# A change to a kernel

A Trainium2 kernel in raw Bass. Each change is traced through the code before it is run; then its result is given, and at the end why.

## The inputs

From the reference program:

~~~python
kernel_name = 'mk_conv_seq_d2_conv_nchw128_9f30ec'
~~~

The reference program's inputs, by name, type and shape:

~~~text
x: float32 [4, 128, 64, 64]
L0_conv_gamma: float32 [128]
L0_conv_beta: float32 [128]
L0_conv_wq: float32 [128, 128]
L0_conv_bq: float32 [128]
L0_conv_wk: float32 [128, 128]
L0_conv_bk: float32 [128]
L0_conv_wv: float32 [128, 128]
L0_conv_bv: float32 [128]
L0_conv_wo: float32 [128, 128]
L0_conv_bo: float32 [128]
L1_conv_theta_w: float32 [64, 128]
L1_conv_theta_b: float32 [64]
L1_conv_phi_w: float32 [64, 128]
L1_conv_phi_b: float32 [64]
L1_conv_g_w: float32 [64, 128]
L1_conv_g_b: float32 [64]
L1_conv_W_w: float32 [128, 64]
L1_conv_W_b: float32 [128]
~~~

## The kernel

This version passes the check below. Parts that the changes do not touch are left out, as marked.

~~~python
from contextlib import ExitStack
import concourse.bass as bass
from concourse import mybir
F32 = mybir.dt.float32
F32R = mybir.dt.float32r
ACT = mybir.ActivationFunctionType
ALU = mybir.AluOpType
AXX = mybir.AxisListType.X
P = 128
B = 4
L = 4096
CI = 64
N = 512
QW = 1024
NQ = L // QW
NT = N // P
NG = L // N
MT = QW // P
NM = NQ * MT
SCALE = float(P) ** -0.5
EPS = 1e-6
GROUP_CHANNELS = 4
SCORES_AT = {0: 0, 2: 1, 4: 2, 5: 3}
EXP_AT = {1: 0, 3: 1, 5: 2, 6: 3}
PT_RING = 4
PV_LAG = 2
WHOLE = (0, 1)
SPLIT = (2, 3)
NW, NS = len(WHOLE), len(SPLIT)
HL_RING = 4
U_STATS = 0
U_PROJ = 1
U_Q0 = U_PROJ + NQ + 1
U_S0 = U_Q0 + 1
U_V = U_S0 + NT
U_G0 = U_V + NQ - 1
PER_G0 = NQ * NT + 1 + 3
U_PHI = U_G0 + PER_G0 * NG - NT - 1
U_TH0 = U_PHI + NQ - 1
U_G1 = U_TH0 + 2
PER_G1 = NQ * NT + 2
U_OUT = U_G1 + PER_G1 * NG
USES = U_OUT + NQ
CREDIT = 1
assert USES % 2 == 0 and PER_G0 % 2 == 0 and PER_G1 % 2 == 0
def score_use_0(q, t):
    return q * NT + t + (1 if q == NQ - 1 else 0)
PREV_S = U_G0 + score_use_0(NQ - 1, 0) - PER_G0
assert PREV_S == U_S0
U_QPROJ = (NQ - 1) * NT
def w_use(j, last):
    return (NQ - 1) * NT + j if last else NQ * NT + 1 + j
U_TH, U_G = NT, (NQ - 1) * NT + 1
U_PHI3 = U_G - 1
def use_1(u, first):
    return U_G1 + PER_G1 + u - (first and u <= U_PHI3)
def score_use_1(n, first):
    return use_1(n + (n >= NT) + (n >= (NQ - 1) * NT), first)
def build(nc, x, out, w):
    with ExitStack() as ctx:
        def sb(name, shape, dt=F32):
            return ctx.enter_context(nc.sbuf_tensor(name, shape, dt))
        def sem(name):
            return ctx.enter_context(nc.semaphore(name))
        slot = [ctx.enter_context(nc.psum_tensor(f"score_slot{i}", [P, QW], F32)) for i in range(2)]
        pair = [ctx.enter_context(nc.psum_tensor(f"bank_pair{i}", [P, QW], F32)) for i in range(2)]
# ... lines 67 to 89 left out
        zeros = sb("zeros", [P, N])
        gsb = sb("g_rows", [P, NT * CI])
        gtmp = sb("g_weighted", [P, NS * CI])
        gwh = [sb(f"g_whole{i}", [P, NW, P]) for i in range(2)]
        ident, gmat, ones = sb("ident", [P, P]), sb("gmat", [P, P]), sb("ones", [P, P])
        identr = sb("identr", [P, P], F32R)
        wq, wqs, wk, wv, wo, wvo = [sb(n + "_sb", [P, P]) for n in ("wq", "wqs", "wk", "wv", "wo", "wvo")]
        wth, wph, wout = [sb(n, [P, P]) for n in ("wth_sb", "wph_sb", "wout_sb")]
        wg = sb("wg_sb", [P, CI])
        vec = sb("vec", [P, 16])
        gamma, beta, bq, bk, bv, bo, bth, bph, bout = [vec[:, i:i + 1] for i in range(9)]
        qb, kb, vb, zero, eps = [vec[:, i:i + 1] for i in range(9, 14)]
        gbrow, gbb = sb("gbrow_sb", [1, CI]), sb("gbb", [P, CI])
        bst, mv = sb("bst", [P, NG, 6]), sb("mv", [P, 2])
        gn = sb("gn", [P, 8])
        dmean, e2, std, rstd, gmean, gain = [gn[:, i:i + 1] for i in range(6)]
        st0 = sb("st0", [P, 8 * 16])
        nm_first, z_first = st0[:, 0:NT], st0[:, NT:2 * NT]
        nmg = st0[:, 16:32].rearrange("p (q t) -> p q t", q=NQ)
        zg = st0[:, 32:48].rearrange("p (q t) -> p q t", q=NQ)
        nmin, zsum, zrec = st0[:, 8:12], st0[:, 12:16], st0[:, 48:52]
        diff, efac = st0[:, 64:80], st0[:, 80:96]
        ez, wgt = st0[:, 96:112], st0[:, 112:128]
        whr = sb("w_hi", [P, 16], F32R)
        wlr = sb("w_lo", [P, 16], F32R)
        st1 = sb("st1", [P, 8 * 16])
        nm1 = st1[:, 0:16].rearrange("p (q t) -> p q t", q=NQ)
        z1 = st1[:, 16:32].rearrange("p (q t) -> p q t", q=NQ)
        nmin1, zsum1, zrec1 = st1[:, 32:36], st1[:, 36:40], st1[:, 40:44]
        diff1, efac1, ez1, wgt1 = [st1[:, 48 + 16 * i:64 + 16 * i] for i in range(4)]
        def qt(a):
            return a.rearrange("p (q t) -> p q t", q=NQ)
        def tq(a):
            return a.rearrange("p q t -> p t q")
        s_wl = sem("weights_loaded")
        s_const, s_setup_pe, s_setup = sem("constants"), sem("setup_products"), sem("setup_done")
        s_full = [sem(f"slot_full{i}") for i in range(2)]
        s_free = [sem(f"slot_free{i}") for i in range(2)]
        s_x = [sem(f"x_loaded{i}") for i in range(NQ)]
        s_bs, s_mv, s_gm, s_dm, s_e2, s_std, s_rstd, s_gain = [
            sem(n) for n in ("chunk_stats", "channel_stats", "group_mean", "mean_offset", "second_moment",
                             "std", "rstd", "gain")]
        s_xcopy, s_xn = sem("x_copied"), sem("x_normalised")
        s_ph = sem("projection_hi")
        s_qhi = sem("q_hi")
        s_max, s_cp = sem("max0"), sem("first_quarter_stats")
        s_t = [sem(f"transposed{i}") for i in range(2)]
        s_hi = sem("pt_hi")
        s_lo = [sem(f"pt_lo{i}") for i in range(2)]
        s_pv = [sem(f"pv_done{i}") for i in range(PT_RING)]
        s_oev = [sem(f"sum_evacuated{i}") for i in range(2)]
        s_mn, s_df, s_e, s_ez, s_zs, s_zr, s_w, s_wh, s_wlo = [
            sem(n) for n in ("nmin0", "diff0", "efac0", "ez0", "zsum0", "zrec0", "wgt0", "w_hi0", "w_lo0")]
        s_wb = sem("weights_broadcast")
        s_pr, s_h1, s_h2, s_x1 = sem("weighted"), sem("half_sum"), sem("quarter_sum"), sem("x1_group")
        s_phi = sem("phi_hi")
        s_thh, s_th, s_xs, s_gs = sem("theta_hi"), sem("theta_staged"), sem("x_staged"), sem("g_rows_ready")
        s_az = sem("acc_zeroed")
        s_max1, s_hi1, s_lo1 = sem("max1"), sem("p1_hi"), sem("p1_lo")
        s_mn1, s_df1, s_e1, s_ez1, s_zs1, s_zr1, s_w1 = [
            sem(n) for n in ("nmin1", "diff1", "efac1", "ez1", "zsum1", "zrec1", "wgt1")]
        s_gw, s_gt, s_gh, s_g = sem("g_whole_ready"), sem("g_weighted"), sem("g_hi"), sem("g_ready")
        s_pvs = [sem(f"pv1_split{i}") for i in range(HL_RING)]
        s_pvf = sem("pv1_whole")
        s_acc = [sem(f"acc_added{i}") for i in range(2)]
        s_out = sem("stored")
        class Groups:
            def __init__(self, eng, b, g, groups):
                self.eng, self.made = eng, {}
                self.run, self.off = (b * groups, g) if isinstance(g, int) else (b * groups + g, 0)
            def __call__(self, k, n):
                if k not in self.made:
                    self.made[k] = self.eng.snap(self.run * k)
                return self.made[k] + (self.off * k + n)
        class Uses:
            def __init__(self, eng, b, g=0, per=0):
                fixed = isinstance(g, int)
                run = b * (USES // 2) if fixed else b * (USES // 2) + g * (per // 2)
                self.base = run if isinstance(run, int) else eng.snap(run)
                self.off = g * (per // 2) if fixed else 0
            def before(self, u):
                return self.base + (CREDIT + self.off + u // 2)
            def done(self, u):
                return self.base + (self.off + u // 2 + 1)
        def wait_full(eng, uses, u):
            eng.wait_ge(s_full[u % 2], uses.done(u))
        def wait_given_up(eng, uses, u):
            eng.wait_ge(s_free[u % 2], uses.before(u) + 1)
        def pool_copy(dst, src, n):
            return nc.gpsimd.tensor_tensor(dst, src, n, ALU.add)
        block = ctx.enter_context(nc.Block())
        @block.sync
        def _(sp):
            for s in (*s_free, *s_lo, *s_oev, *s_pv, *s_t, *s_pvs, *s_acc, s_pr, s_h1, s_h2):
                sp.sem_inc(s, CREDIT)
            sp.sem_inc(s_out, 16 * CREDIT)
            for dst, src in w:
                tile = {"wq": wq, "wk": wk, "wv": wv, "wo": wo, "wg": wg, "gbrow": gbrow, "gamma": gamma,
                        "beta": beta, "bq": bq, "bk": bk, "bv": bv, "bo": bo, "bout": bout,
                        "wth0": wth[:, 0:CI], "wth1": wth[:, CI:P], "wph0": wph[:, 0:CI], "wph1": wph[:, CI:P],
                        "wout0": wout[0:CI, :], "wout1": wout[CI:P, :],
                        "bth0": vec[0:CI, 6:7], "bth1": vec[CI:P, 6:7],
                        "bph0": vec[0:CI, 7:8], "bph1": vec[CI:P, 7:8]}[dst]
                sp.dma_start(tile[:, :] if hasattr(tile, "name") else tile, src).then_inc(s_wl, 16)
            def load(b):
                for c in range(NQ):
                    sp.dma_start(xc[:, c * QW:(c + 1) * QW], x[b, :, c * QW:(c + 1) * QW]).then_inc(s_x[c], 16)
            def store(b):
                uses = Uses(sp, b)
                for c in range(NQ):
                    wait_given_up(sp, uses, U_OUT + c)
                    sp.dma_start(out[b, :, c * QW:(c + 1) * QW], xr[:, c * QW:(c + 1) * QW]).then_inc(s_out, 16)
            load(0)
            with sp.Fori(0, B - 1) as b:
                sp.wait_ge(s_pvs[NS - 1], b * (NG * NQ * NS // HL_RING) + (NG - 1) * (NQ * NS // HL_RING) + 1 + CREDIT)
                load(b + 1)
                store(b)
            store(B - 1)
            sp.wait_ge(s_out, 16 * (NQ * B + CREDIT))
        @block.tensor
        def _(pe):
# ... lines 211 to 215 left out
            mm(pair[1][:, 1:2], wk[:, :], beta, start=True, stop=True)
            mm(pair[1][:, 2:2 + CI], ones[0:1, :], gbrow[:, :], start=True, stop=True).then_inc(s_setup_pe, 1)
            pe.wait_ge(s_setup, 1)
            mm(pair[0][:, N:N + 1], wvo[:, :], beta, start=True, stop=False)
            mm(pair[0][:, N:N + 1], wo[:, :], bv, start=False, stop=True).then_inc(s_setup_pe, 1)
            pe.wait_ge(s_setup, 2)
            def scores_0(uses, u, q, t):
                pe.wait_ge(s_free[u % 2], uses.before(u))
                s = slot[u % 2]
                for a, kk, first, last in ((qh, kh, True, False), (qh, kl, False, False), (ql, kh, False, True)):
                    for c in range(2):
                        ins = mm(s[:, c * N:(c + 1) * N], a[:, t * P:(t + 1) * P],
                                 kk[:, q * QW + c * N:q * QW + (c + 1) * N], start=first, stop=last)
                ins.then_inc(s_full[u % 2], 1)
            def qproj(uses, u, cols):
                pe.wait_ge(s_free[u % 2], uses.before(u))
                mm(slot[u % 2][:, 0:N], wqs[:, :], cols, start=True, stop=True).then_inc(s_full[u % 2], 1)
            def group_0(b, g, last):
                uses = Uses(pe, b, g, PER_G0)
                gi = Groups(pe, b, g, NG)
                def transpose(n):
                    if n % MT == 0:
                        u = U_G0 + score_use_0(n // MT - 1, 0) if n else PREV_S
                        wait_given_up(pe, uses, u + NT - 2)
                        wait_given_up(pe, uses, u + NT - 1)
                    pe.wait_ge(s_lo[n % 2], gi(NM // 2, CREDIT + n // 2))
                    for t in range(NT):
                        ins = pe.transpose(t_bank[n % 2][:, t * P:(t + 1) * P],
                                           p0[(n // MT) % 2][:, t, (n % MT) * P:(n % MT + 1) * P], ident[:, :])
                    ins.then_inc(s_t[n % 2], 1)
                def pv(n):
                    q, j = n // MT, n % MT
                    if j == 0:
                        pe.wait_ge(s_oev[q % 2], gi(2, CREDIT + q // 2))
                    pe.wait_ge(s_lo[n % 2], gi(NM // 2, CREDIT + n // 2 + 1))
                    ob, c = o_bank[q % 2], slice(n * P, (n + 1) * P)
                    mm(ob, vh[:, c], pth[n % PT_RING], start=(j == 0), stop=False)
                    mm(ob, vl[:, c], pth[n % PT_RING], start=False, stop=False)
                    mm(ob, vh[:, c], ptl[n % PT_RING], start=False, stop=(j == MT - 1)).then_inc(
                        s_pv[n % PT_RING], 1)
                def weights(j):
                    u = U_G0 + w_use(j, last)
                    if j == 0:
                        pe.wait_ge(s_wlo, gi(1, 1))
                    pe.wait_ge(s_free[u % 2], uses.before(u))
                    for i, q in enumerate(((0, 1), (2,), (3,))[j]):
                        for t in range(NT):
                            dst = slot[u % 2][:, i * N + t * P:i * N + (t + 1) * P]
                            k = q * NT + t
                            mm(dst, whr[:, k:k + 1].broadcast_to([P, P]), identr[:, :], start=True, stop=False)
                            ins = mm(dst, wlr[:, k:k + 1].broadcast_to([P, P]), identr[:, :], start=False, stop=True)
                    ins.then_inc(s_full[u % 2], 1)
                for n in range(NM):
                    q, j = n // MT, n % MT
                    transpose(n)
                    if j in SCORES_AT and not (last and q == NQ - 1):
                        t = SCORES_AT[j]
                        if q == NQ - 1 and t == 0:
                            wait_given_up(pe, uses, U_G0 + U_QPROJ)
                        scores_0(uses, U_G0 + score_use_0(q, t), (q + 1) % NQ, t)
                    if q == NQ - 2 and j == 6 and not last:
                        qproj(uses, U_G0 + U_QPROJ, xc[:, bass.ts(g + 1, N)])
                    if q == NQ - 1 and j >= 6:
                        weights(j - 6)
                    if n >= PV_LAG:
# ... lines 281 to 283 left out
                pv(NM - 1)
            def iteration_1(b, g, has_pv, has_scores):
                first_run = not has_pv
                uses = Uses(pe, b, g, PER_G1)
                gi = Groups(pe, b, g, NG)
                def scores(n):
                    q, t = n // NT, n % NT
                    u = score_use_1(n, first_run)
                    if q == 0 and has_pv:
                        pe.wait_ge(s_th, gi(NT, t + 1))
                    if n == 0 and not has_pv:
                        wait_given_up(pe, Uses(pe, b), U_TH0)
                    pe.wait_ge(s_free[u % 2], uses.before(u))
                    for ph, first in ((phh, True), (phl, False)):
                        for c in range(2):
                            ins = mm(slot[u % 2][:, c * N:(c + 1) * N], th[:, t * P:(t + 1) * P],
                                     ph[:, q * QW + c * N:q * QW + (c + 1) * N], start=first, stop=not first)
                    ins.then_inc(s_full[u % 2], 1)
                def theta():
                    u = use_1(U_TH, first_run)
                    pe.wait_ge(s_free[u % 2], uses.before(u))
                    mm(slot[u % 2][:, 0:N], wth[:, :], xr[:, bass.ds(g * N + 2 * N, N)],
                       start=True, stop=True).then_inc(s_full[u % 2], 1)
                def grows():
                    u = use_1(U_G, first_run)
                    pe.wait_ge(s_xs, gi(1, 2))
                    pe.wait_ge(s_free[u % 2], uses.before(u))
                    for t in range(NT):
                        ins = mm(slot[u % 2][:, t * CI:(t + 1) * CI], xs[:, t * P:(t + 1) * P], wg[:, :],
                                 start=True, stop=True)
                    ins.then_inc(s_full[u % 2], 1)
                def pv(n):
# ... lines 316 to 325 left out
                    else:
                        m = q * NS + t - NW
                        if t == NW:
                            pe.wait_ge(s_g, gi(NQ, q + 1))
                        pe.wait_ge(s_lo1, gi(NQ * NS, m + 1))
                        for part in (hlh, hll):
                            for c in range(2):
# ... lines 333 to 336 left out
                for q in range(NQ):
# ... lines 338 to 343 left out
                    for what in order:
                        if what == "P":
                            pv(first + np_)
                            np_ += 1
# ... lines 348 to 350 left out
                        if (q, ns) == (NQ - 1, 0):
                            if not has_pv:
                                phi(b, g, NQ - 1)
                            grows()
                        scores(first + ns)
                        ns += 1
                    if not has_scores and q > 0:
                        project_out(b, q - 1)
            def phi(b, g, c):
                uses = Uses(pe, b, g, PER_G1)
                u = U_PHI + c if c < NQ - 1 else use_1(U_PHI3, False)
                pe.wait_ge(s_x1, b * NG + (c + 1) * (QW // N))
                pe.wait_ge(s_free[u % 2], uses.before(u))
                for i in range(2):
                    ins = mm(slot[u % 2][:, i * N:(i + 1) * N], wph[:, :],
                             xr[:, c * QW + i * N:c * QW + (i + 1) * N], start=True, stop=True)
                ins.then_inc(s_full[u % 2], 1)
            def project_out(b, c):
                uses = Uses(pe, b)
                u = U_OUT + c
                pe.wait_ge(s_acc[c % 2], b * (NG * 2) + (NG - 1) * 2 + c // 2 + 1 + CREDIT)
                pe.wait_ge(s_free[u % 2], uses.before(u))
                for i in range(2):
                    ins = mm(slot[u % 2][:, i * N:(i + 1) * N], wout[:, :],
                             acc[:, c * QW + i * N:c * QW + (i + 1) * N], start=True, stop=True)
                ins.then_inc(s_full[u % 2], 1)
# ... lines 377 to 384 left out
                def project(u, c, is_k):
                    pe.wait_ge(s_xn, b * NQ + c + 1)
                    pe.wait_ge(s_free[u % 2], uses.before(u))
                    if is_k:
                        for i in range(2):
                            ins = mm(slot[u % 2][:, i * N:(i + 1) * N], wk[:, :],
                                     xc[:, c * QW + i * N:c * QW + (i + 1) * N], start=True, stop=True)
                    else:
                        for i in range(MT):
                            ins = mm(slot[u % 2][:, i * P:(i + 1) * P], xc[:, c * QW + i * P:c * QW + (i + 1) * P],
                                     wvo[:, :], start=True, stop=True)
                    ins.then_inc(s_full[u % 2], 1)
# ... lines 397 to 419 left out
        def _(act):
            def exp0(uses, u, t, nm, z, dst):
                act.activation(dst, slot[u % 2][:, :], ACT.Exp, bias=nm, accum_out=z).then_inc(s_free[u % 2], 1)
            def group_0(b, g, last):
                uses = Uses(act, b, g, PER_G0)
                gi = Groups(act, b, g, NG)
                def hi(n):
                    act.wait_ge(s_t[n % 2], gi(NM // 2, CREDIT + n // 2 + 1))
                    act.wait_ge(s_pv[n % PT_RING], gi(NM // PT_RING, CREDIT + n // PT_RING))
                    act.activation(pth[n % PT_RING], t_bank[n % 2], ACT.Copy).then_inc(s_hi, 1)
                def sum_out(q):
                    n = q * MT + MT - 1
                    act.wait_ge(s_h1, gi(1, CREDIT + 0))
                    act.wait_ge(s_pv[n % PT_RING], gi(NM // PT_RING, CREDIT + n // PT_RING + 1))
                    act.activation(osb[:, q * N:(q + 1) * N], o_bank[q % 2], ACT.Copy).then_inc(s_oev[q % 2], 1)
                def weights_out(j):
                    u = U_G0 + w_use(j, last)
                    wait_full(act, uses, u)
                    act.wait_ge(s_h2, gi(1, CREDIT + 0))
                    n0, n1 = ((0, 2), (2, 3), (3, 4))[j]
                    act.activation(wb[:, n0 * N:n1 * N], slot[u % 2][:, 0:(n1 - n0) * N], ACT.Copy).then_inc(
                        s_free[u % 2], 1)
                for n in range(NM):
                    q, j = n // MT, n % MT
                    hi(n)
                    if q == NQ - 2 and j == 6 and not last:
                        wait_full(act, uses, U_G0 + U_QPROJ)
                        act.activation(qh, slot[(U_G0 + U_QPROJ) % 2][:, 0:N], ACT.Identity, bias=qb).then_inc(
                            s_qhi, 1)
                    if j in EXP_AT and not (last and q == NQ - 1):
                        t = EXP_AT[j]
                        u = U_G0 + score_use_0(q, t)
# ... lines 452 to 456 left out
                        else:
                            exp0(uses, u, t, nmg[:, q + 1, t:t + 1], zg[:, q + 1, t:t + 1], p0[(q + 1) % 2][:, t, :])
                    if q == NQ - 1 and j == 2:
                        act.wait_ge(s_df, gi(1, 1))
                        act.activation(efac, diff, ACT.Exp).then_inc(s_e, 1)
                    if j == PV_LAG + 1 and q > 0:
                        sum_out(q - 1)
                weights_out(0)
# ... lines 465 to 467 left out
            def iteration_1(b, g, has_pv, has_scores):
                first_run = not has_pv
                uses = Uses(act, b, g, PER_G1)
                gi = Groups(act, b, g, NG)
                def hi(n):
                    q, t = n // NT, n % NT
                    if t in SPLIT:
                        m = q * NS + t - NW
                        act.wait_ge(s_pvs[m % HL_RING], gi(NQ * NS // HL_RING, CREDIT + m // HL_RING))
                        act.activation(hlh[m % HL_RING], f[:, q, t, :], ACT.Copy).then_inc(s_hi1, 1)
                def theta_hi():
                    u = use_1(U_TH, first_run)
                    wait_full(act, uses, u)
                    if has_pv:
                        act.wait_ge(s_th, gi(NT, NT))
                    act.activation(tn, slot[u % 2][:, 0:N], ACT.Identity, bias=bth).then_inc(s_thh, 1)
                def exp1(n):
                    q, t = n // NT, n % NT
                    u = score_use_1(n, first_run)
                    act.wait_ge(s_max1, gi(NQ * NT, NQ * NT + n + 1))
                    if has_pv and t in WHOLE:
                        act.wait_ge(s_pvf, gi(NQ * NW, q * NW + t + 1))
                    elif has_pv:
                        act.wait_ge(s_lo1, gi(NQ * NS, q * NS + t - NW + 1))
                    act.activation(f[:, q, t, :], slot[u % 2][:, :], ACT.Exp, bias=nm1[:, q, t:t + 1],
                                   accum_out=z1[:, q, t:t + 1]).then_inc(s_free[u % 2], 1)
                if has_pv:
                    hi(NW)
                for q in range(NQ):
                    n = q * NT
                    if has_pv:
                        hi(n + NW + 1)
                    if has_scores:
                        if q == 1:
                            theta_hi()
                        if q == NQ - 1 and not has_pv:
                            phi_hi(b, g, q)
                        exp1(n)
                        exp1(n + 1)
                    if has_pv and q < NQ - 1:
                        hi(n + NT + NW)
                    if has_scores:
                        exp1(n + 2)
                        exp1(n + 3)
                if has_scores:
                    act.wait_ge(s_df1, gi(1, 2))
                    act.activation(efac1, diff1, ACT.Exp).then_inc(s_e1, 1)
            def phi_hi(b, g, c):
                uses = Uses(act, b, g, PER_G1)
                u = U_PHI + c if c < NQ - 1 else use_1(U_PHI3, False)
                wait_full(act, uses, u)
                act.activation(phh[:, c * QW:(c + 1) * QW], slot[u % 2][:, :], ACT.Identity,
                               bias=bph).then_inc(s_phi, 1)
            act.wait_ge(s_setup, 2)
            with act.Fori(0, B) as b:
                uses = Uses(act, b)
                act.wait_ge(s_out, b * (16 * NQ) + 16 * CREDIT)
                for c in range(NQ):
                    act.wait_ge(s_x[c], b * 16 + 16)
                    act.activation(xr[:, c * QW:(c + 1) * QW], xc[:, c * QW:(c + 1) * QW], ACT.Identity,
                                   bias=vb).then_inc(s_xcopy, 1)
                wait_full(act, uses, U_STATS)
                act.activation(std, slot[U_STATS % 2][:, N:N + 1], ACT.Sqrt, bias=eps).then_inc(s_std, 1)
                def high(u, dst, bias):
                    wait_full(act, uses, u)
                    act.activation(dst, slot[u % 2][:, :], ACT.Identity, bias=bias).then_inc(s_ph, 1)
# ... lines 534 to 555 left out
        def _(dve):
            def minus(dst, src, bias, high):
                return dve.scalar_tensor_tensor(out=dst, in0=src, scalar=bias, in1=high.bitcast(F32),
                                                op0=ALU.add, op1=ALU.subtract)
            dve.memset(zero, 0.0)
            dve.memset(eps, EPS)
# ... lines 562 to 564 left out
            dve.wait_ge(s_wl, 16 * len(w))
            dve.tensor_scalar(wqs[:, :], wq[:, :], SCALE, None, ALU.mult)
            dve.wait_ge(s_setup_pe, 1)
            dve.tensor_copy(wvo[:, :], pair[0][:, 0:P]).then_inc(s_setup, 1)
            dve.tensor_scalar(qb, pair[1][:, 0:1], bq, SCALE, ALU.add, ALU.mult)
            dve.tensor_tensor(kb, pair[1][:, 1:2], bk, ALU.add)
            dve.tensor_copy(gbb[:, :], pair[1][:, 2:2 + CI])
            dve.wait_ge(s_setup_pe, 2)
            dve.tensor_tensor(vb, pair[0][:, N:N + 1], bo, ALU.add).then_inc(s_setup, 1)
            def softmax_weights(i, nm, z, nmn, df, e, ezt, zs, zr, wt, s):
                s_mn_, s_df_, s_e_, s_ez_, s_zs_, s_zr_, s_w_ = s
                if df is not None:
                    dve.tensor_reduce(nmn, tq(nm), AXX, ALU.min).then_inc(s_mn_, 1)
                    dve.wait_ge(s_mn_, i(1, 1))
                    dve.tensor_tensor(qt(df), nmn.unsqueeze(1).broadcast_to([P, NQ, NT]), nm,
                                      ALU.subtract).then_inc(s_df_, 1)
                if e is not None:
                    dve.wait_ge(s_e_, i(1, 1))
                    dve.tensor_tensor(qt(ezt), qt(e), z, ALU.mult).then_inc(s_ez_, 1)
                    dve.wait_ge(s_ez_, i(1, 1))
                    dve.tensor_reduce(zs, tq(qt(ezt)), AXX, ALU.add).then_inc(s_zs_, 1)
                    dve.wait_ge(s_zs_, i(1, 1))
                    dve.reciprocal(zr, zs).then_inc(s_zr_, 1)
                    dve.wait_ge(s_zr_, i(1, 1))
                    dve.tensor_tensor(qt(wt), qt(e), zr.unsqueeze(1).broadcast_to([P, NQ, NT]),
                                      ALU.mult).then_inc(s_w_, 1)
            def group_0(b, g, last):
                uses = Uses(dve, b, g, PER_G0)
                gi = Groups(dve, b, g, NG)
                chain = (s_mn, s_df, s_e, s_ez, s_zs, s_zr, s_w)
                def lo(n):
                    dve.wait_ge(s_hi, gi(NM, n + 1))
                    dve.tensor_tensor(ptl[n % PT_RING], t_bank[n % 2], pth[n % PT_RING].bitcast(F32),
                                      ALU.subtract).then_inc(s_lo[n % 2], 1)
                for n in range(NM):
                    q, j = n // MT, n % MT
                    lo(n)
                    if q == NQ - 2 and j == 6 and not last:
                        dve.wait_ge(s_qhi, gi(1, 2))
                        u = U_G0 + U_QPROJ
                        minus(ql, slot[u % 2][:, 0:N], qb, qh).then_inc(s_free[u % 2], 1)
                    if j in SCORES_AT and not (last and q == NQ - 1):
                        t = SCORES_AT[j]
                        u = U_G0 + score_use_0(q, t)
                        wait_full(dve, uses, u)
                        dst = nm_first[:, t:t + 1] if q == NQ - 1 else nmg[:, q + 1, t:t + 1]
                        dve.tensor_reduce(dst, slot[u % 2][:, :], AXX, ALU.max, negate=True).then_inc(s_max, 1)
                    if q == 0 and j == 1:
                        wait_given_up(dve, uses, PREV_S + NT - 2)
                        wait_given_up(dve, uses, PREV_S + NT - 1)
                        dve.tensor_copy(nmg[:, 0, :], nm_first).then_inc(s_cp, 1)
                        dve.tensor_copy(zg[:, 0, :], z_first).then_inc(s_cp, 1)
                    if q == NQ - 1 and j == 1:
                        u = U_G0 + score_use_0(NQ - 2, NT - 1)
                        wait_given_up(dve, uses, u - 1)
                        wait_given_up(dve, uses, u)
                        dve.wait_ge(s_cp, gi(2, 2))
                        softmax_weights(gi, nmg, zg, nmin, diff, None, None, None, None, None, chain)
                    if q == NQ - 1 and j == 3:
                        softmax_weights(gi, None, zg, None, None, efac, ez, zsum, zrec, wgt, chain)
                        dve.wait_ge(s_w, gi(1, 1))
                        dve.wait_ge(s_pr, gi(1, CREDIT + 0))
                        dve.tensor_copy(whr[:, :], wgt).then_inc(s_wh, 1)
                        dve.wait_ge(s_wh, gi(1, 1))
                        dve.tensor_tensor(wlr[:, :], wgt, whr[:, :].bitcast(F32), ALU.subtract).then_inc(s_wlo, 1)
            def iteration_1(b, g, has_pv, has_scores):
                first_run = not has_pv
                uses = Uses(dve, b, g, PER_G1)
                gi, gth = Groups(dve, b, g, NG), Groups(dve, b, g, NG + 1)
                nxt = Groups(dve, b, g + 1, NG)
                def add_sum(q):
                    m = q * NS + NS - 1
                    dve.wait_ge(s_pvs[m % HL_RING], gi(NQ * NS // HL_RING, CREDIT + m // HL_RING + 1))
                    dve.wait_ge(s_acc[q % 2], gi(2, CREDIT + q // 2))
                    dve.tensor_tensor(acc[:, q * QW:(q + 1) * QW], pair[q % 2][:, :], acc[:, q * QW:(q + 1) * QW],
                                      ALU.add).then_inc(s_acc[q % 2], 1)
                def lo(n):
                    q, t = n // NT, n % NT
                    m = q * NS + t - NW
                    dve.wait_ge(s_hi1, gi(NQ * NS, m + 1))
                    dve.tensor_tensor(hll[m % HL_RING], f[:, q, t, :], hlh[m % HL_RING].bitcast(F32),
                                      ALU.subtract).then_inc(s_lo1, 1)
                def maximum(n):
                    u = score_use_1(n, first_run)
                    wait_full(dve, uses, u)
                    dve.tensor_reduce(nm1[:, n // NT, n % NT:n % NT + 1], slot[u % 2][:, :], AXX, ALU.max,
                                      negate=True).then_inc(s_max1, 1)
                def theta_lo():
                    u = use_1(U_TH, first_run)
                    dve.wait_ge(s_thh, gth(1, 3))
                    minus(tn[CI:P, :], slot[u % 2][CI:P, 0:N], bth[CI:P, :], tn[CI:P, :]).then_inc(s_free[u % 2], 1)
                def g_rows():
                    u = use_1(U_G, first_run)
                    wait_full(dve, uses, u)
                    if has_pv:
                        dve.wait_ge(s_g, gi(NQ, NQ))
                    dve.tensor_tensor(gsb[:, :].rearrange("p (t c) -> p t c", t=NT),
                                      slot[u % 2][:, 0:NT * CI].rearrange("p (t c) -> p t c", t=NT),
                                      gbb[:, :].unsqueeze(1).broadcast_to([P, NT, CI]),
                                      ALU.add).then_inc(s_free[u % 2], 1)
                for q in range(NQ):
                    n = q * NT
                    if has_pv:
                        lo(n + NW)
                    if has_scores:
                        if q == 1:
                            theta_lo()
                        if q == NQ - 1:
                            if not has_pv:
                                phi_lo(b, g, q)
                            g_rows()
                        maximum(n)
                    if has_pv:
                        lo(n + NW + 1)
                    if has_scores:
                        maximum(n + 1)
                    if has_pv and q > 0:
                        add_sum(q - 1)
                        if not has_scores and q > 1:
                            final_sum(b, q - 2)
                    if has_scores:
                        maximum(n + 2)
                        maximum(n + 3)
                if has_scores:
                    for v in (2, 3):
                        wait_given_up(dve, uses, score_use_1((NQ - 1) * NT + v, first_run))
                    softmax_weights(nxt, nm1, z1, nmin1, diff1, efac1, ez1, zsum1, zrec1, wgt1,
                                    (s_mn1, s_df1, s_e1, s_ez1, s_zs1, s_zr1, s_w1))
                if has_pv:
                    add_sum(NQ - 1)
            def phi_lo(b, g, c):
                uses = Uses(dve, b, g, PER_G1)
                u = U_PHI + c if c < NQ - 1 else use_1(U_PHI3, False)
                cols = slice(c * QW, (c + 1) * QW)
                dve.wait_ge(s_phi, b * NQ + c + 1)
                minus(phl[:, cols], slot[u % 2][:, :], bph, phh[:, cols]).then_inc(s_free[u % 2], 1)
            def final_sum(b, c):
                uses = Uses(dve, b)
                u = U_OUT + c
                wait_full(dve, uses, u)
                cols = xr[:, c * QW:(c + 1) * QW]
                dve.scalar_tensor_tensor(out=cols, in0=slot[u % 2][:, :], scalar=bout, in1=cols,
                                         op0=ALU.add, op1=ALU.add).then_inc(s_free[u % 2], 1)
            dve.wait_ge(s_setup, 2)
            with dve.Fori(0, B) as b:
                uses = Uses(dve, b)
                for c in range(NG):
                    if c % 2 == 0:
# ... lines 713 to 719 left out
                dve.wait_ge(s_mv, b + 1)
                dve.tensor_tensor(dmean, mv[:, 0:1], slot[u % 2][:, 0:1], ALU.subtract).then_inc(s_dm, 1)
                dve.wait_ge(s_dm, b + 1)
                dve.scalar_tensor_tensor(out=e2, in0=dmean, scalar=dmean, in1=mv[:, 1:2], op0=ALU.mult,
                                         op1=ALU.add).then_inc(s_e2, 1)
                dve.wait_ge(s_std, b + 1)
                dve.reciprocal(rstd, std).then_inc(s_rstd, 1)
                dve.tensor_copy(gmean, slot[u % 2][:, 0:1]).then_inc(s_free[u % 2], 1)
                dve.wait_ge(s_rstd, b + 1)
                dve.tensor_tensor(gain, rstd, gamma, ALU.mult).then_inc(s_gain, 1)
                dve.wait_ge(s_gain, b + 1)
                wait_given_up(dve, uses, u)
                for c in range(NQ):
                    dve.wait_ge(s_xcopy, b * NQ + c + 1)
                    cols = xc[:, c * QW:(c + 1) * QW]
                    dve.tensor_scalar(cols, cols, gmean, gain, ALU.subtract, ALU.mult).then_inc(s_xn, 1)
                def low(u, j, src, dst, bias):
                    dve.wait_ge(s_ph, b * (2 * NQ) + j + 1)
                    minus(dst, slot[u % 2][:, :], bias, src).then_inc(s_free[u % 2], 1)
# ... lines 739 to 743 left out
                for t in range(NT):
                    wait_full(dve, uses, U_S0 + t)
                    dve.tensor_reduce(nm_first[:, t:t + 1], slot[(U_S0 + t) % 2][:, :], AXX, ALU.max,
                                      negate=True).then_inc(s_max, 1)
                for c in range(1, NQ):
                    low(U_V + c - 1, NQ + c, vh[:, c * QW:(c + 1) * QW], vl[:, c * QW:(c + 1) * QW], zero)
                with dve.Fori(0, NG - 1) as g:
                    group_0(b, g, False)
                group_0(b, NG - 1, True)
                for c in range(NQ - 1):
                    phi_lo(b, 0, c)
                dve.wait_ge(s_thh, b * (NG + 1) + 1)
                minus(th[CI:P, :], slot[U_TH0 % 2][CI:P, 0:N], bth[CI:P, :], th[CI:P, :]).then_inc(
                    s_free[U_TH0 % 2], 1)
                dve.wait_ge(s_az, b + 1)
                iteration_1(b, -1, False, True)
                with dve.Fori(0, NG - 1) as g:
                    iteration_1(b, g, True, True)
                iteration_1(b, NG - 1, True, False)
                for c in (NQ - 2, NQ - 1):
                    final_sum(b, c)
        @block.gpsimd
        def _(pool):
            pool.memset(ident[:, :], 0.0).then_inc(s_const, 1)
            pool.memset(gmat[:, :], 1.0 / GROUP_CHANNELS)
            pool.memset(ones[:, :], 1.0)
            pool.memset(zeros[:, :], 0.0)
            for i in range(2):
                pool.memset(gwh[i][:, :, :], 0.0)
            blocks = gmat[:, :].rearrange("p (a c) -> p a c", c=GROUP_CHANNELS)
            pool.drain().then_inc(s_const, 1)
            pool.wait_ge(s_const, 3)
            pool.affine_select(out=ident[:, :], in_=ident[:, :], compare_op=ALU.not_equal, fill=1.0, base=0,
                               pattern=[[-1, P]], channel_multiplier=1)
            pool.affine_select(out=blocks, in_=blocks, compare_op=ALU.is_ge, fill=0.0, base=0,
                               pattern=[[-GROUP_CHANNELS, P // GROUP_CHANNELS], [0, GROUP_CHANNELS]],
                               channel_multiplier=1).then_inc(s_gt, 1)
            pool.wait_ge(s_gt, 1)
            pool.affine_select(out=blocks, in_=blocks, compare_op=ALU.is_ge, fill=0.0, base=GROUP_CHANNELS - 1,
                               pattern=[[GROUP_CHANNELS, P // GROUP_CHANNELS], [0, GROUP_CHANNELS]],
                               channel_multiplier=-1).then_inc(s_const, 1)
            def group_0(b, g, last):
# ... lines 786 to 789 left out
                for i in range(2):
                    pool.wait_ge(s_oev[i], gi(2, CREDIT + 2))
                pool.tensor_tensor(osb, osb, wb, ALU.mult).then_inc(s_pr, 1)
                pool.wait_ge(s_pr, gi(1, CREDIT + 1))
                pool.tensor_tensor(wb[:, 0:QW], osb[:, 0:QW], osb[:, QW:2 * QW], ALU.add).then_inc(s_h1, 1)
                pool.wait_ge(s_h1, gi(1, CREDIT + 1))
                pool.tensor_tensor(xs[:, :], wb[:, 0:N], wb[:, N:2 * N], ALU.add).then_inc(s_h2, 1)
                pool.wait_ge(s_h2, gi(1, CREDIT + 1))
                cols = xr[:, bass.ts(g, N)] if not last else xr[:, g * N:(g + 1) * N]
                pool.tensor_tensor(cols, cols, xs[:, :], ALU.add).then_inc(s_x1, 1)
            def iteration_1(b, g, has_pv, has_scores):
                first_run = not has_pv
                uses = Uses(pool, b, g, PER_G1)
                gi = Groups(pool, b, g, NG)
                rows = gsb[:, :].rearrange("p (t c) -> p t c", t=NT)
                part = gtmp[:, :].rearrange("p (t c) -> p t c", t=NS)
                for q in range(NQ):
                    if has_pv:
                        if q == 0:
                            pool.wait_ge(s_w1, gi(1, 1))
                        pool.wait_ge(s_acc[q % 2], gi(2, CREDIT + q // 2))
                        pool.tensor_tensor(gwh[q % 2][:, :, 0:CI], rows[:, 0:NW, :],
                                           wgt1[:, q * NT:q * NT + NW].unsqueeze(2).broadcast_to([P, NW, CI]),
                                           ALU.mult).then_inc(s_gw, 1)
                        pool.tensor_tensor(part, rows[:, NW:NT, :],
                                           wgt1[:, q * NT + NW:(q + 1) * NT].unsqueeze(2).broadcast_to([P, NS, CI]),
                                           ALU.mult).then_inc(s_gt, 1)
                        pool.wait_ge(s_gt, gi(NQ, q + 2))
                        pool_copy(ghl[q % 2][:, 0:NS, 0:CI], part,
                                  zeros[:, 0:NS * CI].rearrange("p (t c) -> p t c", t=NS)).then_inc(s_gh, 1)
                        pool.wait_ge(s_gh, gi(NQ, q + 1))
                        pool.tensor_tensor(ghl[q % 2][:, 0:NS, CI:P], part, ghl[q % 2][:, 0:NS, 0:CI].bitcast(F32),
                                           ALU.subtract).then_inc(s_g, 1)
                        pool.wait_ge(s_g, gi(NQ, q + 1))
                    if has_scores and q == 1:
                        if has_pv:
                            wait_given_up(pool, uses, use_1(U_G, False) - PER_G1)
                        else:
                            pool.wait_ge(s_x1, b * NG + NG)
                        pool_copy(xs[:, :], xr[:, bass.ds(g * N + N, N)], zeros[:, :]).then_inc(s_xs, 1)
                    if has_scores and q == NQ - 1:
                        wait_given_up(pool, uses, use_1(U_TH, first_run))
                        for t in range(NT):
                            u = score_use_1(q * NT + t, first_run)
                            pool.wait_ge(s_full[u % 2], uses.done(u))
                            pool_copy(th[:, t * P:(t + 1) * P], tn[:, t * P:(t + 1) * P].bitcast(F32),
                                      zeros[:, 0:P]).then_inc(s_th, 1)
            pool.wait_ge(s_setup, 2)
            with pool.Fori(0, B) as b:
                uses = Uses(pool, b)
                with pool.Fori(0, NG - 1) as g:
                    group_0(b, g, False)
                zeros8 = zeros[:, :].unsqueeze(1).broadcast_to([P, NG, N])
                pool_copy(acc[:, :].rearrange("p (a n) -> p a n", a=NG), zeros8, zeros8).then_inc(s_az, 1)
                group_0(b, NG - 1, True)
# ... lines 845 to 848 left out
def kernel(**inputs):
# ... lines 850 to 854 left out
    def given(name, a):
        a = np.ascontiguousarray(a)
        arrays[name] = a
        return nc.dram_tensor(name, a.shape, F32, kind="ExternalInput").ap()
    def col(a):
        return np.asarray(a).reshape(-1, 1)
# ... lines 861 to 877 left out
    out = nc.dram_tensor("out_0", (B, P, 64, 64), F32, kind="ExternalOutput").ap()
# ... lines 879 to 882 left out
~~~

## The check

Each version is built for the chip and then run in the instruction-level simulator with its race detector on. The run must end, and the outputs must be finite and agree with the reference within bounds. A version can fail by a data race, a semaphore race, a deadlock, NaN or inf, wrong values, a read of memory that it has not written, or a refusal by the build. The simulator fills memory that was never written with NaN and refuses most reads of bytes that still belong to an earlier tile.

## Change 1, to the kernel above

~~~diff
--- before.py
+++ after.py
@@ -26,8 +26,11 @@
 PV_LAG = 2
 WHOLE = (0, 1)
 SPLIT = (2, 3)
+HALVES = (slice(0, 2), slice(2, 4))
 NW, NS = len(WHOLE), len(SPLIT)
 HL_RING = 4
+DVE_ORDER = ("M0 L2 M1 L3 M2 M3".split(), "L2 T0 M0 L3 M1 A0 M2 M3".split(), "L2 M0 L3 M1 A1 M2 M3".split(),
+             "L2 G0 M0 L3 M1 D0 A2 M2 R0 M3 W0 D1 A3 R1 W1".split())
 U_STATS = 0
 U_PROJ = 1
 U_Q0 = U_PROJ + NQ + 1
@@ -116,7 +119,8 @@
         nm1 = st1[:, 0:16].rearrange("p (q t) -> p q t", q=NQ)
         z1 = st1[:, 16:32].rearrange("p (q t) -> p q t", q=NQ)
         nmin1, zsum1, zrec1 = st1[:, 32:36], st1[:, 36:40], st1[:, 40:44]
-        diff1, efac1, ez1, wgt1 = [st1[:, 48 + 16 * i:64 + 16 * i] for i in range(4)]
+        diff1, efac1, ez1, wgt1 = [st1[:, 48 + 16 * i:64 + 16 * i].rearrange("p (q t) -> p q t", q=NQ)
+                                   for i in range(4)]
         def qt(a):
             return a.rearrange("p (q t) -> p q t", q=NQ)
         def tq(a):
@@ -147,7 +151,8 @@
         s_az = sem("acc_zeroed")
         s_max1, s_hi1, s_lo1 = sem("max1"), sem("p1_hi"), sem("p1_lo")
         s_mn1, s_df1, s_e1, s_ez1, s_zs1, s_zr1, s_w1 = [
-            sem(n) for n in ("nmin1", "diff1", "efac1", "ez1", "zsum1", "zrec1", "wgt1")]
+            [sem(f"{n}_{half}") for half in ("whole", "split")]
+            for n in ("nmin1", "diff1", "efac1", "ez1", "zsum1", "zrec1", "wgt1")]
         s_gw, s_gt, s_gh, s_g = sem("g_whole_ready"), sem("g_weighted"), sem("g_hi"), sem("g_ready")
         s_pvs = [sem(f"pv1_split{i}") for i in range(HL_RING)]
         s_pvf = sem("pv1_whole")
@@ -491,6 +496,9 @@
                         act.wait_ge(s_lo1, gi(NQ * NS, q * NS + t - NW + 1))
                     act.activation(f[:, q, t, :], slot[u % 2][:, :], ACT.Exp, bias=nm1[:, q, t:t + 1],
                                    accum_out=z1[:, q, t:t + 1]).then_inc(s_free[u % 2], 1)
+                def efac(h):
+                    act.wait_ge(s_df1[h], gi(1, 2))
+                    act.activation(efac1[:, :, HALVES[h]], diff1[:, :, HALVES[h]], ACT.Exp).then_inc(s_e1[h], 1)
                 if has_pv:
                     hi(NW)
                 for q in range(NQ):
@@ -506,12 +514,13 @@
                         exp1(n + 1)
                     if has_pv and q < NQ - 1:
                         hi(n + NT + NW)
+                    if has_scores and q == NQ - 1:
+                        efac(0)
                     if has_scores:
                         exp1(n + 2)
                         exp1(n + 3)
                 if has_scores:
-                    act.wait_ge(s_df1, gi(1, 2))
-                    act.activation(efac1, diff1, ACT.Exp).then_inc(s_e1, 1)
+                    efac(1)
             def phi_hi(b, g, c):
                 uses = Uses(act, b, g, PER_G1)
                 u = U_PHI + c if c < NQ - 1 else use_1(U_PHI3, False)
@@ -662,36 +671,48 @@
                                       slot[u % 2][:, 0:NT * CI].rearrange("p (t c) -> p t c", t=NT),
                                       gbb[:, :].unsqueeze(1).broadcast_to([P, NT, CI]),
                                       ALU.add).then_inc(s_free[u % 2], 1)
+                def offsets(h):
+                    c = HALVES[h]
+                    dve.tensor_reduce(nmin1[:, c], nm1[:, :, c].rearrange("p q t -> p t q"), AXX, ALU.min).then_inc(
+                        s_mn1[h], 1)
+                    dve.wait_ge(s_mn1[h], nxt(1, 1))
+                    dve.tensor_tensor(diff1[:, :, c], nmin1[:, c].unsqueeze(1).broadcast_to([P, NQ, 2]), nm1[:, :, c],
+                                      ALU.subtract).then_inc(s_df1[h], 1)
+                def row_sums(h):
+                    c = HALVES[h]
+                    for t in range(c.start, c.stop):
+                        wait_given_up(dve, uses, score_use_1((NQ - 1) * NT + t, first_run))
+                    dve.wait_ge(s_e1[h], nxt(1, 1))
+                    dve.tensor_tensor(ez1[:, :, c], efac1[:, :, c], z1[:, :, c], ALU.mult).then_inc(s_ez1[h], 1)
+                    dve.wait_ge(s_ez1[h], nxt(1, 1))
+                    dve.tensor_reduce(zsum1[:, c], ez1[:, :, c].rearrange("p q t -> p t q"), AXX, ALU.add).then_inc(
+                        s_zs1[h], 1)
+                def weights_1(h):
+                    c = HALVES[h]
+                    dve.wait_ge(s_zs1[h], nxt(1, 1))
+                    dve.reciprocal(zrec1[:, c], zsum1[:, c]).then_inc(s_zr1[h], 1)
+                    dve.wait_ge(s_zr1[h], nxt(1, 1))
+                    dve.tensor_tensor(wgt1[:, :, c], efac1[:, :, c], zrec1[:, c].unsqueeze(1).broadcast_to([P, NQ, 2]),
+                                      ALU.mult).then_inc(s_w1[h], 1)
                 for q in range(NQ):
-                    n = q * NT
-                    if has_pv:
-                        lo(n + NW)
-                    if has_scores:
-                        if q == 1:
+                    for what in DVE_ORDER[q]:
+                        kind, i = what[0], q * NT + int(what[1])
+                        if kind == "L" and has_pv:
+                            lo(i)
+                        if kind == "M" and has_scores:
+                            maximum(i)
+                        if kind == "A" and has_pv:
+                            add_sum(int(what[1]))
+                            if not has_scores and int(what[1]) > 0:
+                                final_sum(b, int(what[1]) - 1)
+                        if kind == "T" and has_scores:
                             theta_lo()
-                        if q == NQ - 1:
+                        if kind == "G" and has_scores:
                             if not has_pv:
                                 phi_lo(b, g, q)
                             g_rows()
-                        maximum(n)
-                    if has_pv:
-                        lo(n + NW + 1)
-                    if has_scores:
-                        maximum(n + 1)
-                    if has_pv and q > 0:
-                        add_sum(q - 1)
-                        if not has_scores and q > 1:
-                            final_sum(b, q - 2)
-                    if has_scores:
-                        maximum(n + 2)
-                        maximum(n + 3)
-                if has_scores:
-                    for v in (2, 3):
-                        wait_given_up(dve, uses, score_use_1((NQ - 1) * NT + v, first_run))
-                    softmax_weights(nxt, nm1, z1, nmin1, diff1, efac1, ez1, zsum1, zrec1, wgt1,
-                                    (s_mn1, s_df1, s_e1, s_ez1, s_zs1, s_zr1, s_w1))
-                if has_pv:
-                    add_sum(NQ - 1)
+                        if has_scores and kind in "DRW":
+                            {"D": offsets, "R": row_sums, "W": weights_1}[kind](int(what[1]))
             def phi_lo(b, g, c):
                 uses = Uses(dve, b, g, PER_G1)
                 u = U_PHI + c if c < NQ - 1 else use_1(U_PHI3, False)
@@ -760,8 +781,7 @@
                 with dve.Fori(0, NG - 1) as g:
                     iteration_1(b, g, True, True)
                 iteration_1(b, NG - 1, True, False)
-                for c in (NQ - 2, NQ - 1):
-                    final_sum(b, c)
+                final_sum(b, NQ - 1)
         @block.gpsimd
         def _(pool):
             pool.memset(ident[:, :], 0.0).then_inc(s_const, 1)
@@ -806,13 +826,15 @@
                 for q in range(NQ):
                     if has_pv:
                         if q == 0:
-                            pool.wait_ge(s_w1, gi(1, 1))
+                            pool.wait_ge(s_w1[0], gi(1, 1))
                         pool.wait_ge(s_acc[q % 2], gi(2, CREDIT + q // 2))
                         pool.tensor_tensor(gwh[q % 2][:, :, 0:CI], rows[:, 0:NW, :],
-                                           wgt1[:, q * NT:q * NT + NW].unsqueeze(2).broadcast_to([P, NW, CI]),
+                                           wgt1[:, q, HALVES[0]].unsqueeze(2).broadcast_to([P, NW, CI]),
                                            ALU.mult).then_inc(s_gw, 1)
+                        if q == 0:
+                            pool.wait_ge(s_w1[1], gi(1, 1))
                         pool.tensor_tensor(part, rows[:, NW:NT, :],
-                                           wgt1[:, q * NT + NW:(q + 1) * NT].unsqueeze(2).broadcast_to([P, NS, CI]),
+                                           wgt1[:, q, HALVES[1]].unsqueeze(2).broadcast_to([P, NS, CI]),
                                            ALU.mult).then_inc(s_gt, 1)
                         pool.wait_ge(s_gt, gi(NQ, q + 2))
                         pool_copy(ghl[q % 2][:, 0:NS, 0:CI], part,
~~~

### Trace

1. The diff in order.
- Constants: `HALVES` and the four-entry table `DVE_ORDER`.
- `st1`: `diff1, efac1, ez1, wgt1` become `[P, NQ, NT]` views of the same 16-column slices.
- Semaphores: seven single names become lists of two (`whole`, `split`).
- ScalarE: a local `efac(h)`; `efac(0)` runs before `exp1(14)` and `efac(1)` at the end.
- VectorE: `softmax_weights` in iteration 1 becomes `offsets`, `row_sums` and `weights_1` per half, and the order comes from the table. The last loop shrinks to `final_sum(b, NQ - 1)`.
- GpSimd: waits on `s_w1[0]`, then `s_w1[1]`, and slices `wgt1[:, q, HALVES[...]]`.

2. Are there enough semaphores? The printed list comes to 79 before and 86 after, below the 256 of the Trainium skill's overview. No SBUF is added. This closes.

3. Are the views right? `wgt1[:, q, 0:2]` names columns 4q and 4q+1, the same as the old `q * NT:q * NT + NW`. `HALVES[1]` gives 4q+2 and 4q+3. In `offsets(0)`, `nm1[:, :, c].rearrange("p q t -> p t q")` is `[P, 2, 4]`, reduced over q into `[P, 2]`. The broadcast of `nmin1[:, c]` is `[P, 4, 2]` and matches `diff1[:, :, c]`. All are SBUF operands starting at partition 0. The local name `efac` hides the outer tile only inside ScalarE's `iteration_1`; `group_0` still sees the tile. This closes.

4. Do the counts agree? With b=0, g=-1, `nxt` is group 0, so `nxt(1, 1)` is 1. ScalarE has `gi(1, 2)` with g=-1, which is -1+2 = 1. GpSimd at g=0 waits `gi(1, 1)` = 1. For a middle trip g=3, `nxt(1, 1)` = 5, ScalarE 3+2 = 5, and GpSimd at g=4 waits 5. The last scoring trip g=6 gives 8, and GpSimd at g=7 waits 8. For b=1, g=-1: 8-1+2 = 9. Each new semaphore has one incrementing instruction per group. This closes.

5. Does the order deadlock? In quarter 3 VectorE does `L2 G0 M0 L3 M1 D0 A2 M2 R0 M3 W0 D1 A3 R1 W1`. ScalarE does `exp1(12)`, `exp1(13)`, `efac(0)`, `exp1(14)`, `exp1(15)`, `efac(1)`.
`efac(0)` needs D0, which needs nothing beyond M1. R0 needs the exps of 12 and 13 and `efac(0)`, all ahead of `exp1(14)`. M3 needs the scores of 15, whose slot is the one `exp1(13)` or its neighbouring use released. `efac(1)` needs D1, and R1 needs `efac(1)`. A3 needs the split product m=7, whose low part L3 was issued earlier. TensorE's exact `order` is among the omitted lines, so that part stays partly open, but no printed cycle appears.

6. Are the final sums kept? In the run without scores, A1 brings `final_sum(0)`, A2 brings 1, A3 brings 2, and the tail brings 3. The old sequence was add 1, final 0, add 2, final 1, add 3, final 2, final 3. It is the same.

7. Can W0 overwrite `wgt1` while GpSimd still reads the old group's weights? G0 is in front of W0 in quarter 3, and `g_rows` has `dve.wait_ge(s_g, gi(NQ, NQ))`. That increment is the last of GpSimd's weight products for q=3, after its `s_gt` product was waited for. The earlier `gwh` product precedes it on each core's own partitions. This closes.

8. Can `efac1`, `diff1` or `z1` be overwritten too early? The next group's `efac(0)` waits for the next `s_df1[0]`, issued after W1. The next `exp1` needs `s_max1` from the next M0, also after W1. The next D0 rewrites `diff1` after R0 and R1 have waited for the ScalarE reads through `s_e1`. This closes.

9. Who orders the reads of `nm1`? Before the change, VectorE waited for both `wait_given_up` calls of v = 2 and 3. Those exps had waited for `s_max1` up to n=15, so every maximum had completed before `softmax_weights` read `nm1`. That wait pair is removed from this place. The replacement waits are in `row_sums`, not in `offsets`.

10. Take M1 then D0 in quarter 3. `maximum(13)` runs
`dve.tensor_reduce(nm1[:, n // NT, n % NT:n % NT + 1], ...)`, writing column `nm1[:, 3, 1]`, then increments `s_max1`. The very next VectorE instruction is
`dve.tensor_reduce(nmin1[:, c], nm1[:, :, c]..., ALU.min)` with c = 0:2, which reads `nm1[:, 3, 0]` and `nm1[:, 3, 1]`. VectorE waits for no `s_max1` value and no `s_free` of uses 12 or 13 between them. The wait inside `maximum(13)` is on `s_full`, which precedes the write. `dve.wait_ge(s_mn1[h], ...)` comes only after the reading reduce.
Does queue order suffice? The Trainium skill on VectorE says the DRAIN does not make a same-engine read-after-write safe: with no semaphore between, a `[P,1]` statistic from `tensor_reduce` used by the next op as its scalar is read stale. Here it is a tensor input instead of a scalar, but the page's second case, a `tensor_copy` of the tail just written, covers that. The hazard is present on every trip, first with g=-1 of image 0.

11. M3 then D1: does the same hold? W0 lies between. Its reciprocal is issued after M3 on a strict FIFO engine, and W0 waits for `s_zr1[0]` before D1. That separates `nm1[:, 3, 3]` from its reader. `weights_1` waits for `s_zs1[h]` and `s_zr1[h]`, and `row_sums` for `s_ez1[h]`, so those chains are ordered.

12. Weighing: counts, shapes, write-after-read pairs and the order of the queues hold as far as printed. The unordered pair is M1's write of `nm1[:, 3, 1]` against D0's read, certain in the code on every schedule. The forecast is that the race detector reports it at the first `iteration_1(b, -1, False, True)`, before any output is compared.

Verdict before the run: it fails with a data race (chance of passing: 10 in 100).

### Result

The version failed with a data race.

~~~text
RaceCondition: Single-core race (core 0)
READ(st1) without proper synchronization with prior op WRITE(st1) which is DVE instruction #529, but this READ is only synchronized with DVE instructions through #528.
Prior Instruction I-3248 : DVE TensorReduce wait:S[slot_full0]>=R[DVE_tmp_3245] out=[dt.float32@st1_set+12:[[128, 128], [1, 1]]] in=[dt.float32@score_slot0_set:[[1024, 128], [1, 1024]]] op=AluOpType.max axis=AxisListType.X negate=True  update:S[max1]++1
Current Instruction I-3251 : DVE TensorReduce out=[dt.float32@st1_set+32:[[128, 128], [1, 2]]] in=[dt.float32@st1_set:[[128, 128], [1, 2], [4, 4]]] op=AluOpType.min axis=AxisListType.X  update:S[nmin1_whole]++1
~~~

## Trying a fix

Step 10 found this fault. Prior DVE instruction #529 is `maximum(13)`, writing `st1_set+12` before `S[max1]++1`; the current TensorReduce reads `nm1` into `st1_set+32`, synchronised only through #528. The repair makes `offsets` wait for `s_max1` through its half's last maximum.

~~~diff
--- before.py
+++ after.py
@@ -674,4 +674,5 @@
                 def offsets(h):
                     c = HALVES[h]
+                    dve.wait_ge(s_max1, nxt(NQ * NT, (NQ - 1) * NT + c.stop))
                     dve.tensor_reduce(nmin1[:, c], nm1[:, :, c].rearrange("p q t -> p t q"), AXX, ALU.min).then_inc(
                         s_mn1[h], 1)
~~~

At g=-1 of image 0 the waits ask for 14 and 16, exactly the maxima already issued before D0 and D1; each later group adds 16. No wait can therefore need a later VectorE instruction, and later increments are ordered after it. The new risks are one more snapped value on VectorE and a second fault hidden behind the first, perhaps in the interleaved halves or in TensorE's left-out order. Neither shows in the printed code, so passing is likely. Chance of passing: 84 in 100.

The patched version passed the check.

The check passed; the patched version was not run on a chip. The try's "`maximum(13)`, writing `st1_set+12`" is false: +12 is column 12, written by `maximum(12)`. The patch cures both writes all the same, since target 14 counts M0 and M1. Target 16 adds nothing that W0's wait on `s_zr1[0]` had not ordered. D0 gives up only its start before M1 completes; the table and halves stay.

## Why change 1 failed

Two writes, not one, are unordered before D0. `offsets(0)` reads `nm1[:, :, 0:2]`, so it takes column 12 from M0 (n=12) as well as column 13 from M1. The reported writer is M0, whose write the trace does not name as unordered: column 12 is `nm1[:, 3, 0]`, and its score use is even, hence slot 0, while M1's is on slot 1.

The old code was protected by `wait_given_up` for v = 2 and 3: those exps had waited for `s_max1` through n=15. The change left such waits only in `row_sums`, after the reduce.

The deciding rule is in the Trainium skill on VectorE: the DRAIN does not make a same-engine read-after-write safe. One intervening op removed the stale read there, so column 12 is likely safe on a chip, but column 13 has none. A stale finite minimum mostly cancels in `efac1`/`zsum1`; unwritten bytes on the first trip need not.

The trace in hindsight. The forecast was right, decided by steps 9 and 10: the removed waits, then M1 directly followed by D0. Step 12 is false in "The unordered pair is M1's write of `nm1[:, 3, 1]`", expected to be what the detector reports: M0's write is unordered too, and the message names that one. Recounted and standing: 79 and 86 semaphores, targets 1, 5, 8 and 9, and the order of the final sums. Step 11 stands: D1 was already ordered. Step 7 leaves out that `g_rows` waits on `s_g` only under `has_pv`; on trip g=-1 of a later image it is the `s_pvs` wait of the last `add_sum(3)`, behind TensorE's own wait on `s_g`, that keeps W0 after GpSimd's reads, with the increment of `s_pvs` among the left-out lines. Step 5 rested partly on TensorE's left-out `order`; the patched version, with the table's order unchanged, ended without deadlock. No second fault showed.

To carry over. When a reduction is moved ahead of the waits that used to precede it, list every column it reads and find, for each same-engine writer, an explicit drain or a semaphore wait that stands before the read and counts that write's completion, a later compute instruction's on the same engine, or an increment by another engine that had itself waited for it, as the old `wait_given_up` calls did. A wait placed after the reduce, or queue order alone, does not order it.
